# A change to a kernel

A Trainium2 kernel in raw Bass. Each change is traced through the code before it is run; then its result is given, and at the end why.

## The inputs

From the reference program:

~~~python
kernel_name = 'mk_adaln_d1_jaxref_r8_c681f4'
~~~

The reference program's inputs, by name, type and shape:

~~~text
L0_attn_x: float32 [8, 512, 128]
L0_attn_w_qkv: float32 [384, 128]
L0_attn_w_out: float32 [128, 128]
L0_attn_b_out: float32 [128]
L0_ffn_k0: bool [256, 512]
L0_ffn_k1: bool [512, 512]
L0_ffn_k2: bool [512, 128]
L0_ffn_s0: float32 []
L0_ffn_s1: float32 []
L0_ffn_s2: float32 []
L0_c: float32 [8, 128]
L0_wmod: float32 [128, 768]
~~~

## The kernel

This version passes the check below. Parts that the changes do not touch are left out, as marked.

~~~python
from contextlib import ExitStack
import numpy as np
import concourse.bass as bass
from concourse import mybir
F32 = mybir.dt.float32
BF16 = mybir.dt.bfloat16
U8 = mybir.dt.uint8
ALU = mybir.AluOpType
ACT = mybir.ActivationFunctionType
AX_X = mybir.AxisListType.X
P = 128
B = 8
S = 512
D = 128
H = 16
HD = D // H
QUAD = 4
NQ = H // QUAD
TB = S // P
HALF = 2 * S
F = 512
KC = F // P
PARTS = 3
NROW = PARTS * PARTS * HD
MROW = 96
EPS = 1e-5
TWO_ONES = float(np.array([0x3F803F80], np.uint32).view(np.float32)[0])
E_DMAS = PARTS + 1
SCALE = HD ** -0.5
FIRST = -1
PATHS = "VVDDVVAAVAVDVAAD"
P_RING = 8
F_RING = 2
LAG = 2
def before(kinds, n):
    return sum(PATHS[m] in kinds for m in range(n + 1))
N_A = before("A", H - 1)
N_V = before("V", H - 1)
N_P = N_A + N_V
assert N_P % 2 == 0
CHUNKS = 4
assert CHUNKS == KC == TB
def short(name, off, step, place=0, point="e"):
    return name, off, [(step, place, CHUNKS)], (step, point)
def long_(name, off, step):
    return name, off, [(step, 0, CHUNKS // 2), (step, 1, CHUNKS // 2)], (step + 1, "s")
MISC = [
# ... lines 48 to 52 left out
MISC_LAST = {
# ... lines 54 to 60 left out
            long_("y", -2, 8)],
}
EVENTS = {
    "den_ln": (7, 1), "den_exp": (8, 0), "att": (8, 1, "pool"), "st2": (13, 0), "mv2": (14, 0), "rs2_ln": (14, 1),
    "rs2_exp": (15, 0), "x1n": (15, 0, "pool"), "w2g": (11, 1), "wog": (5, 1), "xbg": (7, 1),
}
EVENTS_LAST = {
    B - 1: {"st2": (10, 0), "mv2": (10, 1), "rs2_ln": (11, 0), "rs2_exp": (11, 0), "x1n": (11, 1, "dve"), "w2g": (6, 1)},
    B: {"den_ln": (7, 0), "den_exp": (7, 1), "att": (8, 0, "dve"), "st2": (8, 1), "mv2": (9, 0), "rs2_ln": (9, 0),
        "rs2_exp": (9, 0), "x1n": (9, 0, "dve"), "w2g": (6, 1)},
    B + 1: {"w2g": (5, 1)},
}
def is_first(b):
    return isinstance(b, int) and b == FIRST
def misc_of(b):
    return MISC_LAST.get(b, MISC) if isinstance(b, int) else MISC
def event(b, name):
    return EVENTS_LAST.get(b, {}).get(name, EVENTS[name]) if isinstance(b, int) else EVENTS[name]
def live(beta):
    return not isinstance(beta, int) or 0 <= beta < B
def adaln_block(nc, x, w_qkv, w_out, b_out, k0, k1, k2, s0, s1, s2, c, wmod, out):
    x_t = x.rearrange("b (t p) d -> p (b t) d", p=P)
    parts_q = nc.dram_tensor("parts_q", (NQ, PARTS, QUAD * HD, S), BF16, kind="Internal").ap()
    parts_k = nc.dram_tensor("parts_k", (NQ, PARTS, QUAD * HD, S), BF16, kind="Internal").ap()
    gate_rows = nc.dram_tensor("gate_rows", (B, 3 * D), F32, kind="Internal").ap()
    out_t = out.rearrange("b (t p) d -> p (b t) d", p=P)
    with ExitStack() as ctx:
        def sb(name, shape, dt=F32):
            return ctx.enter_context(nc.sbuf_tensor(name, shape, dt))
        def sem(name):
            return ctx.enter_context(nc.semaphore(name))
        Z = ctx.enter_context(nc.psum_tensor("Z", [P, 2, HALF], F32))
        SA = ctx.enter_context(nc.psum_tensor("SA", [P, 2, S], F32))
        OP = ctx.enter_context(nc.psum_tensor("OP", [P, S], F32))
        MB = ctx.enter_context(nc.psum_tensor("MB", [P, S], F32))
        QH = sb("QH", [P, H, S], BF16)
        KH = sb("KH", [P, H, S], BF16)
        prob = sb("prob", [P, P_RING, TB * S])
        cub = sb("cub", [P, F_RING, 2, HALF])
        sq = sb("sq", [P, 2, HALF])
        zc = sb("zc", [P, 2, S])
        Vq = sb("Vq", [P, TB, H, HD, 2])
        Vn = sb("Vn", [P, TB, H, HD])
        SQ = sb("SQ", [P, PARTS, S], BF16)
        SK = sb("SK", [P, PARTS, S], BF16)
        rem = sb("rem", [P, 2, S])
        mx = sb("mx", [P, 2, QUAD * TB])
        ms = sb("ms", [QUAD * TB, P])
        mrem = sb("mrem", [QUAD * TB, P])
        mp = sb("mp", [QUAD * TB, PARTS, P], BF16)
        OT = sb("OT", [P, 2, S])
        nd = sb("nd", [P, 2, S])
        num, den = nd[:, 0, :], nd[:, 1, :]
# ... lines 114 to 123 left out
        x1n = sb("x1n", [P, TB, D])
        h2T = sb("h2T", [P, S])
        hid = [sb("hid0", [P, KC, S]), sb("hid1", [P, KC, S])]
# ... lines 127 to 136 left out
        sv = sb("sv", [P, 3])
        st1 = sb("st1", [P, TB, 6])
        mv1 = sb("mv1", [P, TB, 2])
        rs1 = sb("rs1", [P, TB])
        st2 = sb("st2", [P, TB, 6])
        mv2 = sb("mv2", [P, TB, 2])
        rs2 = sb("rs2", [P, TB])
        epst = sb("epst", [P, 1])
        stage = prob[:, 0, :]
        w_rows = stage[:, 0:4 * D].rearrange("p (k d) -> p k d", k=4)
        wm = stage[:, 512:512 + 6 * D]
        csil = stage[:, 1296:1296 + B]
# ... lines 149 to 168 left out
        s_eps = sem("s_eps")
# ... lines 170 to 188 left out
        s_parts = {n: sem("s_parts_" + n) for n in "qk"}
        s_z = sem("s_z")
        s_sq = sem("s_sq")
        s_za = sem("s_za")
        s_zv = sem("s_zv")
        s_cv = sem("s_cv")
        s_q1 = sem("s_q1")
        s_cp = sem("s_cp")
        s_ln = sem("s_ln")
        s_p = sem("s_p")
        s_pv = sem("s_pv")
        s_a = sem("s_a")
# ... lines 201 to 206 left out
        s_ot = sem("s_ot")
        s_gat = [sem(f"s_gat{g}") for g in range(2)]
        s_vq = sem("s_vq")
        s_one = sem("s_one")
        s_made = {m[0]: sem("made_" + m[0]) for m in MISC}
        s_taken = {m[0]: sem("taken_" + m[0]) for m in MISC}
# ... lines 213 to 217 left out
        s_xb = sem("s_xb")
        s_st1 = sem("s_st1")
        s_mv1 = sem("s_mv1")
        s_ln1 = sem("s_ln1")
        s_rs1 = sem("s_rs1")
        s_xn = sem("s_xn")
        s_st2 = sem("s_st2")
        s_mv2 = sem("s_mv2")
        s_ln2 = sem("s_ln2")
        s_rs2 = sem("s_rs2")
        s_x1n = sem("s_x1n")
        s_x1k = sem("s_x1k")
        s_dln = sem("s_dln")
        s_dinv = sem("s_dinv")
        s_att = sem("s_att")
        s_out = sem("s_out")
        def need(eng, s, n):
            if not isinstance(n, int) or n > 0:
                eng.wait_ge(s, n)
        def apart(eng, b):
            if not isinstance(b, int):
                eng.sem_inc(s_apart)
        def z_taken(eng, b, n, h):
            need(eng, s_cv, 2 * H * b + 2 * n + h + 1)
            if h == 0 and PATHS[n] == "A":
                need(eng, s_za, b * N_A + before("A", n))
            if h == 0 and PATHS[n] == "V":
                need(eng, s_zv, b * N_V + before("V", n))
        def cubic_ready(eng, b, n, h):
            need(eng, s_cv, 2 * H * b + 2 * n + h + 1)
            if h == 0 and PATHS[n] != "D":
                need(eng, s_cp, b * N_P + before("AV", n))
        def of_vector(n, h):
            return slice(S if h == 0 and PATHS[n] != "D" else 0, HALF)
        def quad_before(b, n):
            return (b, n // QUAD + 1) if n // QUAD < NQ - 1 else (b + 1, 0)
        tail = [(b, i) for b in (B - 1, B, B + 1) for i, m in enumerate(misc_of(b))
                if b > B - 1 or m[2][0][0] > 8]
        BANKS = 3
        def bank_of(b, i):
            if is_first(b) and misc_of(b)[i][0] == "k":
                return SA[:, 0, :], None
            if not isinstance(b, int) or (b, i) not in tail:
                return MB[:, :], None
            k = tail.index((b, i))
            return (SA[:, k % BANKS - 1, :] if k % BANKS else MB[:, :]), k
        def products_at(b, n, points):
            return [(name, b + off, bank_of(b, i)[0]) for i, (name, off, _, (step, point)) in enumerate(misc_of(b))
                    if step == n and point in points and live(b + off)]
        def logits_bank(b, beta, h, qt):
            pair = (TB * h + qt) // 2
            if is_first(b) and pair % 3:
                return Z[:, pair % 3 - 1, :].rearrange("p (t s) -> p t s", t=2)
            return SA
        def batches(body):
            def run(eng):
                for b in range(FIRST, 3):
                    body(b)
                with eng.Fori(3, B - 2) as b:
                    body(b)
                for b in range(B - 2, B + 2):
                    body(b)
            return run
        def col(i, b):
            return mod[:, i, bass.ds(b, 1)]
# ... lines 283 to 302 left out
        def misc_prev(b, i):
            while True:
                i, b = (i - 1, b) if i else (len(misc_of(b - 1)) - 1, b - 1)
                name, off = misc_of(b)[i][:2]
                if live(b + off):
                    return name, b + off
                if isinstance(b, int) and b < -2:
                    return None
# ... lines 311 to 377 left out
        def pe_batch(pe, b):
# ... lines 379 to 415 left out
            def maxima_across(n):
                beta, g = quad_before(b, n)
                if n % QUAD or not live(beta):
                    return
                follows = n != 8 or live(b + 1)
                pe.wait_ge(s_mx, TB * H * beta + TB * QUAD * (g + 1) + (2 if follows else 0))
                nc.tensor.transpose(SA[0:QUAD * TB, 1, 0:P], mx[:, g % 2, :], ident[:, :]).then_inc(s_mt, 1)
            def with_v(n):
# ... lines 424 to 432 left out
                for j in range(QUAD):
                    hh = QUAD * g + j
                    mm = nc.tensor.matmul(OP[32 * j:32 * j + 2 * HD, :], Vq[:, tb, hh, :, :].rearrange("p d a -> p (d a)"),
                                          prob[:, hh % P_RING, tb * S:(tb + 1) * S],
                                          start=(tb == 0), stop=(tb == TB - 1), skip_group_check=True)
                mm.then_inc(s_pv, 1)
            for n in range(H):
                logits(n, (0, 1))
# ... lines 441 to 447 left out
                scores(b, n + 1, 1)
        def misc_at(pe, b, n, place):
            for i, (_, _, pieces, _) in enumerate(misc_of(b)):
                done = 0
                for step, where, count in pieces:
                    if (step, where) == (n, place):
                        misc_product(pe, b, i, range(done, done + count))
                    done += count
        @block.tensor
        def _(pe):
            pe_setup(pe)
            batches(lambda b: pe_batch(pe, b))(nc.tensor)
        def act_setup(act):
            nc.scalar.preload_act_table_set("natural_log_exp_and_others")
            act.wait_ge(ld_c, 16)
            nc.scalar.activation(c_exp, c_rows, ACT.Exp, scale=-1.0).then_inc(s_cexp, 1)
            act.wait_ge(s_eps, 1)
            act.wait_ge(s_mv1, 1)
            nc.scalar.activation(rs1[:, :], mv1[:, :, 1], ACT.Ln, bias=epst[:, 0:1]).then_inc(s_ln1, 1)
            act.wait_ge(s_ln1, 1)
            nc.scalar.activation(rs1[:, :], rs1[:, :], ACT.Exp, scale=-0.5).then_inc(s_rs1, 1)
            act.wait_ge(s_mod, 3)
        def act_batch(act, b):
            def from_z(n, h):
                if not live(b):
                    return
                i = 2 * H * b + 2 * n + h
                need(act, s_z, i + 1)
                if h == 0 and PATHS[n] == "A":
                    k = before("AV", n) - 1
                    need(act, s_cp, b * N_P + k - 1)
                    nc.scalar.activation(zc[:, k % 2, :], Z[:, h, 0:S], ACT.Copy).then_inc(s_za, 1)
                part = of_vector(n, h)
                need(act, s_cv, i - 1)
                nc.scalar.activation(sq[:, h, part], Z[:, h, part], ACT.Square).then_inc(s_sq, 1)
            def log_of(n):
                beta, m = (b, n - 1) if n else (b - 1, H - 1)
                if live(beta):
                    cubic_ready(act, beta, m, 0)
                    cubic_ready(act, beta, m, 1)
                    nc.scalar.activation(cub[:, m % F_RING], cub[:, m % F_RING], ACT.Ln, scale=-1.0,
                                         bias=2.0).then_inc(s_ln, 1)
            def exp_of(n):
                beta, m = (b, n - 1) if n else (b - 1, H - 1)
                if live(beta):
                    need(act, s_ln, H * beta + m + 1)
                    if isinstance(beta, int) and beta == 0 and m == 0:
                        act.wait_ge(s_wts, 2)
                        act.wait_ge(s_W0, 2)
                        act.wait_ge(s_gw, 16)
                    need(act, s_pv, QUAD * (NQ * beta + m // QUAD - 1))
                    nc.scalar.activation(prob[:, m % P_RING, :], cub[:, m % F_RING].rearrange("p a n -> p (a n)"),
                                         ACT.Exp, scale=-1.0).then_inc(s_p, 1)
            def misc(n, place):
                def at(step, where, beta):
                    return (n, place) == (step, where) and live(beta)
                for name, beta, bank in products_at(b, n, "sme") if place else ():
                    if name == "hT":
                        act.wait_ge(s_made["hT"], beta + 1)
                        need(act, s_made["v"], beta)
                        nc.scalar.activation(hT[:, :], bank, ACT.Identity, scale=col(1, beta), bias=col(0, beta))\
                            .then_inc(s_taken["hT"], 1)
                    if name in "qk" and is_first(b):
                        act.wait_ge(s_made[name], beta + 1)
                        nc.scalar.activation((SQ if name == "q" else SK)[:, 0, :], bank, ACT.Copy,
                                             scale=SCALE if name == "q" else 1.0).then_inc(s_part1, 1)
                    if name == "h2T":
                        act.wait_ge(s_made["h2T"], beta + 1)
                        need(act, s_made["l0_3"], beta)
                        nc.scalar.activation(h2T[:, :], bank, ACT.Identity, scale=col(3, beta), bias=col(2, beta))\
                            .then_inc(s_taken["h2T"], 1)
                if at(*event(b, "den_ln"), b - 1):
                    for g in range(2):
                        act.wait_ge(s_gat[g], b * (NQ // 2) * QUAD * 16)
                    nc.scalar.activation(den, den, ACT.Ln).then_inc(s_dln, 1)
                if at(*event(b, "den_exp"), b - 1):
                    act.wait_ge(s_dln, b)
                    nc.scalar.activation(den, den, ACT.Exp, scale=-1.0).then_inc(s_dinv, 1)
                if at(9, 0, b + 2):
                    act.wait_ge(s_mv1, b + 3)
                    need(act, s_xn, b + 2)
                    nc.scalar.activation(rs1[:, :], mv1[:, :, 1], ACT.Ln, bias=epst[:, 0:1]).then_inc(s_ln1, 1)
                if at(9, 1, b + 2):
                    act.wait_ge(s_ln1, b + 3)
                    nc.scalar.activation(rs1[:, :], rs1[:, :], ACT.Exp, scale=-0.5).then_inc(s_rs1, 1)
                if at(*event(b, "rs2_ln"), b - 1):
                    act.wait_ge(s_mv2, b)
                    need(act, s_x1n, b - 1)
                    nc.scalar.activation(rs2[:, :], mv2[:, :, 1], ACT.Ln, bias=epst[:, 0:1]).then_inc(s_ln2, 1)
                if at(*event(b, "rs2_exp"), b - 1):
                    act.wait_ge(s_ln2, b)
                    nc.scalar.activation(rs2[:, :], rs2[:, :], ACT.Exp, scale=-0.5).then_inc(s_rs2, 1)
            for n in range(H):
                from_z(n, 0)
                log_of(n)
                misc(n, 0)
                from_z(n, 1)
                exp_of(n)
                misc(n, 1)
        @block.scalar
        def _(act):
            act_setup(act)
            batches(lambda b: act_batch(act, b))(nc.scalar)
        def dve_setup(dve):
            nc.vector.memset(epst[:, :], EPS).then_inc(s_eps, 1)
            dve.wait_ge(s_xa, 16)
            for t in range(TB):
                bn = nc.vector.bn_stats(st1[:, t, :], xa[:, t, :])
            bn.then_inc(s_st1, 1)
            dve.wait_ge(s_st1, 1)
            for t in range(TB):
                bn = nc.vector.bn_aggr(mv1[:, t, :], st1[:, t, :])
            bn.then_inc(s_mv1, 1)
            dve.wait_ge(s_cexp, 1)
            nc.vector.tensor_scalar(c_exp, c_exp, 1.0, None, ALU.add).then_inc(s_silu, 1)
            dve.wait_ge(s_silu, 1)
            nc.vector.reciprocal(c_inv, c_exp).then_inc(s_silu, 1)
            dve.wait_ge(s_silu, 2)
            nc.vector.tensor_tensor(c_sil, c_rows, c_inv, ALU.mult).then_inc(s_silu, 1)
            dve.wait_ge(s_rs1, 1)
            for t in range(TB):
                last = nc.vector.tensor_scalar(xn[:, t, :], xa[:, t, :], mv1[:, t, 0:1], rs1[:, t:t + 1],
                                               ALU.subtract, ALU.mult)
            last.then_inc(s_xn, 1)
            dve.wait_ge(s_csT, 1)
            nc.vector.tensor_copy(csil, MB[:, 0:B]).then_inc(s_csil, 1)
            dve.wait_ge(s_wT, 1)
            for i, w in enumerate((wq, wk)):
                nc.vector.tensor_copy(w[:, :].rearrange("p (g d j) -> p g d j", g=NQ, d=HD),
                                      SA[:, 0, i * D:(i + 1) * D].rearrange("p (g j d) -> p g d j", g=NQ, d=HD))
            nc.vector.tensor_copy(wv[:, :], SA[:, 0, 2 * D:3 * D])
            nc.vector.tensor_copy(wo[:, :], SA[:, 0, 3 * D:4 * D]).then_inc(s_wcp, 1)
            dve.wait_ge(s_modp, 1)
            M4 = MB[:, 64:64 + 4 * B].rearrange("p (i b) -> p i b", i=4)
            nc.vector.tensor_copy(mod[:, :, :], M4).then_inc(s_mod, 1)
            dve.wait_ge(s_mod, 1)
            for i in (1, 3):
                nc.vector.tensor_scalar(mod[:, i, :], mod[:, i, :], 1.0, None, ALU.add).then_inc(s_mod, 1)
        def dve_gates(dve):
            dve.wait_ge(s_gatep, 1)
            nc.vector.tensor_copy(g_in, SA[0:B, 1, 0:2 * D]).then_inc(s_gate, 1)
            dve.wait_ge(s_gate, 1)
            nc.vector.tensor_scalar(g_sign, g_in, 0.0, 2.0, ALU.is_ge, ALU.mult)
            nc.vector.tensor_scalar(g_abs, g_in, -1.0, None, ALU.mult).then_inc(s_gate, 1)
            dve.wait_ge(s_gate, 2)
            nc.vector.tensor_tensor(g_abs, g_abs, g_in, ALU.max).then_inc(s_gate, 1)
            dve.wait_ge(s_gate, 3)
            nc.vector.tensor_scalar(g_abs, g_abs, 0.25, None, ALU.max)
            nc.vector.tensor_scalar(g_sign, g_sign, -1.0, None, ALU.add).then_inc(s_gate, 1)
            dve.wait_ge(s_gate, 4)
            nc.vector.tensor_tensor(g_sign, g_sign, g_abs, ALU.mult).then_inc(s_gate, 1)
# ... lines 599 to 602 left out
            nc.vector.tensor_scalar(g_row[:, 2 * D:3 * D], g_sign[:, D:2 * D], sv[0:B, 2:3], None, ALU.mult)\
                .then_inc(s_gate, 1)
            nc.vector.tensor_scalar(sv[:, 0:2], sv[:, 0:2], 2.0, None, ALU.mult).then_inc(s_sv, 1)
            nc.vector.memset(OP[:, :], 0.0)
            dve.wait_ge(s_sv, 1)
# ... lines 608 to 611 left out
        def dve_batch(dve, b):
            def from_z(n, h):
                if not live(b):
                    return
                if h == 0 and PATHS[n] == "V":
                    k = before("AV", n) - 1
                    need(dve, s_z, 2 * H * b + 2 * n + 1)
                    need(dve, s_cp, b * N_P + k - 1)
                    nc.vector.tensor_copy(zc[:, k % 2, :], Z[:, h, 0:S]).then_inc(s_zv, 1)
                need(dve, s_sq, 2 * H * b + 2 * n + h + 1)
                need(dve, s_p, H * b + n + 1 - F_RING)
                part = of_vector(n, h)
                nc.vector.scalar_tensor_tensor(cub[:, n % F_RING, h, part], sq[:, h, part], 3.0, Z[:, h, part],
                                               ALU.add, ALU.mult).then_inc(s_cv, 1)
            def maxima(n, qts):
                beta, g = (b, n // QUAD + 2) if n < 8 else (b + 1, n // QUAD - 2)
                if not live(beta):
                    return
                j = n % QUAD
                i = TB * H * beta + TB * (QUAD * g + j) + qts[0]
                need(dve, s_a, i + len(qts))
                if j == 0 and qts[0] == 0:
                    need(dve, s_mt, NQ * beta + g - 1)
                nc.vector.tensor_reduce(mx[:, g % 2, j * TB + qts[0]:j * TB + qts[-1] + 1],
                                        logits_bank(b, beta, QUAD * g + j, qts[0])[:, qts[0] % 2:qts[-1] % 2 + 1, :],
                                        AX_X, ALU.max).then_inc(s_mx, len(qts))
            def take_maxima(n):
                beta, g = quad_before(b, n)
                if n % QUAD or not live(beta):
                    return
                i = NQ * beta + g
                dve.wait_ge(s_mt, i + 1)
                need(dve, s_mp, 4 * i)
                nc.vector.tensor_scalar(ms[:, :], SA[0:QUAD * TB, 1, 0:P], -1.0, -1.0, ALU.mult, ALU.add)\
                    .then_inc(s_ms, 1)
            def relu_of(name, beta, bank):
                layer, m = int(name[1]), int(name[3])
                dve.wait_ge(s_made[name], beta + 1)
                last = "l1_3" if layer == 0 else "y"
                if m == 0:
                    need(dve, s_made[last], beta)
                nc.vector.tensor_scalar(hid[layer][:, m, :], bank, sv[:, layer:layer + 1], 0.0, ALU.mult, ALU.max)\
                    .then_inc(s_taken[name], 1)
            def misc(n, place):
                def at(step, where, beta):
                    return (n, place) == (step, where) and live(beta)
                if n % QUAD == (LAG + QUAD - 1) % QUAD and place == 1:
                    q = (n - LAG) // QUAD - 1
                    beta, g = (b, q) if q >= 0 else (b - 1, q + NQ)
                    if live(beta):
                        i = NQ * beta + g
                        dve.wait_ge(s_pv, QUAD * (i + 1))
                        need(dve, s_gat[g % 2], (2 * beta + g // 2) * QUAD * 16)
                        nc.vector.tensor_copy(OT[:, g % 2, :], OP[:, :]).then_inc(s_ot, 1)
                if at(6, 0, b + 2):
                    dve.wait_ge(s_xa, 16 * (b + 3))
                    for t in range(TB):
                        bn = nc.vector.bn_stats(st1[:, t, :], xa[:, t, :])
                    bn.then_inc(s_st1, 1)
                if at(7, 1, b + 2):
                    dve.wait_ge(s_st1, b + 3)
                    need(dve, s_xn, b + 2)
                    apart(dve, b)
                    for t in range(TB):
                        bn = nc.vector.bn_aggr(mv1[:, t, :], st1[:, t, :])
                    bn.then_inc(s_mv1, 1)
                if at(*event(b, "st2"), b - 1):
                    dve.wait_ge(s_taken["x1"], b)
                    for t in range(TB):
                        bn = nc.vector.bn_stats(st2[:, t, :], x1[:, t, :])
                    bn.then_inc(s_st2, 1)
                if at(*event(b, "mv2"), b - 1):
                    dve.wait_ge(s_st2, b)
                    need(dve, s_x1n, b - 1)
                    apart(dve, b)
                    for t in range(TB):
                        bn = nc.vector.bn_aggr(mv2[:, t, :], st2[:, t, :])
                    bn.then_inc(s_mv2, 1)
                if at(*event(b, "att")[:2], b - 1) and event(b, "att")[2] == "dve":
                    dve.wait_ge(s_dinv, b)
                    nc.vector.tensor_tensor(num, num, den, ALU.mult).then_inc(s_att, 1)
                if at(*event(b, "x1n")[:2], b - 1) and event(b, "x1n")[2] == "dve":
                    dve.wait_ge(s_rs2, b)
                    need(dve, s_made["h2T"], b - 1)
                    for t in range(TB):
                        last = nc.vector.tensor_scalar(x1n[:, t, :], x1[:, t, :], mv2[:, t, 0:1], rs2[:, t:t + 1],
                                                       ALU.subtract, ALU.mult)
                    last.then_inc(s_x1n, 1)
            def take_products(b, n, point):
                for name, beta, bank in products_at(b, n, point):
                    bank4 = bank.rearrange("p (t d) -> p t d", t=TB)
                    if name in "qk":
                        i = "qk".index(name)
                        need(dve, s_part3, 2 * (beta - 1) + i + 1)
                        if is_first(b):
                            dve.wait_ge(s_part1, i + 1)
                            nc.vector.scalar_tensor_tensor(rem[:, i, :], bank, (SCALE, 1.0)[i], (SQ, SK)[i][:, 0, :],
                                                           ALU.mult, ALU.subtract).then_inc(s_taken[name], 1)
                        else:
                            dve.wait_ge(s_made[name], beta + 1)
                            nc.vector.tensor_scalar(rem[:, i, :], bank, (SCALE, 1.0)[i], None, ALU.mult)\
                                .then_inc(s_taken[name], 1)
                    elif name[0] == "l":
                        relu_of(name, beta, bank)
                    elif name == "x1":
                        dve.wait_ge(s_made["x1"], beta + 1)
                        dve.wait_ge(s_xbg, beta + 1)
                        need(dve, s_x1k, beta)
                        need(dve, s_x1n, beta)
                        nc.vector.tensor_tensor(x1[:, :, :], bank4, xb[:, :, :], ALU.add).then_inc(s_taken["x1"], 1)
                    elif name == "v":
                        dve.wait_ge(s_made["v"], beta + 1)
                        need(dve, s_vq, NQ * beta)
                        nc.vector.tensor_copy(Vn[:, :, :, :].rearrange("p t h d -> p t (h d)"), bank4)\
                            .then_inc(s_taken["v"], 1)
                    elif name == "y":
                        dve.wait_ge(s_made["y"], beta + 1)
                        need(dve, s_x1k, beta + 1)
                        need(dve, s_out, 16 * beta)
                        nc.vector.tensor_tensor(y[:, :, :], bank4, x1k[:, :, :], ALU.add).then_inc(s_taken["y"], 1)
            for n in range(H):
                from_z(n, 0)
                if n == 0 and isinstance(b, int) and b == B:
                    take_products(b - 1, H, "s")
                take_products(b, n, "s")
                maxima(n, (0, 1))
                take_products(b, n, "m")
# ... lines 739 to 751 left out
        def _(dve):
            dve_setup(dve)
            batches(lambda b: dve_batch(dve, b))(nc.vector)
        def pool_setup(pool):
            nc.gpsimd.memset(ident[:, :], 0.0).then_inc(s_id, 1)
            pool.wait_ge(s_id, 1)
            nc.gpsimd.affine_select(out=ident[:, :], in_=ident[:, :], compare_op=ALU.not_equal, fill=1.0, base=0,
                                    pattern=[[-1, P]], channel_multiplier=1).then_inc(s_id, 1)
            for t in (QH, KH):
                nc.gpsimd.memset(t[:, :, :].bitcast(F32), 0.0).then_inc(s_one, 1)
            pool.wait_ge(s_one, 2)
            nc.gpsimd.memset(KH[MROW:MROW + PARTS, :, :].bitcast(F32), TWO_ONES).then_inc(s_one, 1)
            pool.wait_ge(s_one, 3)
            nc.gpsimd.memset(Vq[:, :, :, :, :], 1.0).then_inc(s_one, 1)
            pool.wait_ge(ld_k, 3 * 16)
            nc.gpsimd.tensor_scalar(W1[:, :, :], k1u, 2.0, -1.0, ALU.mult, ALU.add).then_inc(s_wts, 1)
            nc.gpsimd.tensor_scalar(W2[:, :, :], k2u, 2.0, -1.0, ALU.mult, ALU.add).then_inc(s_wts, 1)
        def pool_batch(pool, b):
            def from_z(n):
                if not live(b) or PATHS[n] == "D":
                    return
                k = before("AV", n) - 1
                if PATHS[n] == "A":
                    need(pool, s_za, b * N_A + before("A", n))
                else:
                    need(pool, s_zv, b * N_V + before("V", n))
                need(pool, s_p, H * b + n + 1 - F_RING)
                zz, cc = zc[:, k % 2, :], cub[:, n % F_RING, 0, 0:S]
                nc.gpsimd.tensor_tensor(cc, zz, zz, ALU.mult).then_inc(s_q1, 1)
                need(pool, s_q1, 2 * (b * N_P + k) + 1)
                apart(pool, b)
                nc.gpsimd.tensor_scalar(cc, cc, 1.0, 3.0, ALU.mult, ALU.add).then_inc(s_q1, 1)
                need(pool, s_q1, 2 * (b * N_P + k) + 2)
                nc.gpsimd.tensor_tensor(cc, cc, zz, ALU.mult).then_inc(s_cp, 1)
            def normalise(beta, src, mv, rs, dst, s_rs, s_free, s_done, free):
                pool.wait_ge(s_rs, beta + 1)
                need(pool, s_free, free)
                apart(pool, beta)
                for t in range(TB):
                    last = nc.gpsimd.tensor_scalar(dst[:, t, :], src[:, t, :], mv[:, t, 0:1], rs[:, t:t + 1],
                                                   ALU.subtract, ALU.mult)
                last.then_inc(s_done, 1)
            def v_in(beta, g):
                if live(beta):
                    i = NQ * beta + g
                    pool.wait_ge(s_taken["v"], beta + 1)
                    need(pool, s_pv, QUAD * (i + 1 - NQ))
                    apart(pool, beta)
                    hs = slice(QUAD * g, QUAD * (g + 1))
                    nc.gpsimd.tensor_copy(Vq[:, :, hs, :, 0], Vn[:, :, hs, :]).then_inc(s_vq, 1)
            def misc(n, place):
                def at(step, where, beta):
                    return (n, place) == (step, where) and live(beta)
                for i, (step, dst) in enumerate(((2, SQ), (3, SK))):
                    if at(step, 0, b + 1):
                        k = 2 * (b + 1) + i + 1
                        pool.wait_ge(s_taken["qk"[i]], b + 2)
                        if not is_first(b):
                            need(pool, s_parts["qk"[i]], (b + 1) * PARTS * 16)
# ... lines 811 to 850 left out
                if at(*event(b, "wog"), b - 1):
                    pool.wait_ge(s_gA, 16 * b)
                    need(pool, s_made["x1"], b - 1)
                    nc.gpsimd.tensor_tensor(woG[:, :], wo[:, :], gA[:, 0:D], ALU.mult).then_inc(s_wog, 1)
                if at(*event(b, "xbg"), b - 1):
                    pool.wait_ge(s_xb, 16 * b)
# ... lines 857 to 861 left out
                if at(0, 0, b - 2) :
                    pool.wait_ge(s_taken["x1"], b - 1)
                    need(pool, s_taken["y"], b - 2)
                    apart(pool, b)
                    nc.gpsimd.tensor_scalar(x1k[:, :, :], x1[:, :, :], 1.0, 0.0, ALU.mult, ALU.add).then_inc(s_x1k, 1)
                if at(*event(b, "x1n")[:2], b - 1) and event(b, "x1n")[2] == "pool":
                    normalise(b - 1, x1, mv2, rs2, x1n, s_rs2, s_made["h2T"], s_x1n, b - 1)
# ... lines 869 to 873 left out
                    v_in(b + 1, 0)
                    v_in(b + 1, 1)
            for n in range(H):
                from_z(n)
                misc(n, 0)
                misc(n, 1)
        @block.gpsimd
        def _(pool):
            pool_setup(pool)
            batches(lambda b: pool_batch(pool, b))(nc.gpsimd)
        def sp_setup(sp):
            sp.dma_start(xa[:, :, :], x_t[:, 0:TB, :]).then_inc(s_xa, 16)
            sp.dma_start(c_rows, c).then_inc(ld_c, 16)
            sp.dma_start(w_rows[:, 0:3, :], w_qkv.rearrange("(k p) d -> p k d", p=P)).then_inc(ld_w, 16)
            sp.dma_start(wm, wmod).then_inc(ld_w, 16)
            sp.dma_start(w_rows[:, 3, :], w_out).then_inc(ld_w, 16)
            for i, s in enumerate((s0, s1, s2)):
                sp.dma_start(sv[:, i:i + 1], s.partition_broadcast(P)).then_inc(ld_s, 16)
            sp.dma_start(bo8, b_out.partition_broadcast(B)).then_inc(ld_s, 16)
            sp.dma_start(k0u, k0.rearrange("(a p) n -> p a n", p=P)).then_inc(ld_k, 16)
            sp.dma_start(k1u, k1.rearrange("(a p) n -> p a n", p=P)).then_inc(ld_k, 16)
            sp.dma_start(k2u, k2.rearrange("(a p) n -> p a n", p=P)).then_inc(ld_k, 16)
        def sp_need(sp, b, s, n):
            need(sp, s, n)
            apart(sp, b)
# ... lines 899 to 958 left out
        def _(sp):
            sp_setup(sp)
            batches(lambda b: sp_batch(sp, b))(nc.sync)
            sp.wait_ge(s_out, 16 * B)
_INS = ["L0_attn_x", "L0_attn_w_qkv", "L0_attn_w_out", "L0_attn_b_out", "L0_ffn_k0", "L0_ffn_k1", "L0_ffn_k2",
        "L0_ffn_s0", "L0_ffn_s1", "L0_ffn_s2", "L0_c", "L0_wmod"]
def kernel(**inputs):
# ... lines 966 to 970 left out
    for name in _INS:
# ... lines 972 to 975 left out
        args.append(nc.dram_tensor(name, a.shape, mybir.dt.from_np(a.dtype), kind="ExternalInput").ap())
    out = nc.dram_tensor("out", (B, S, D), F32, kind="ExternalOutput").ap()
# ... lines 978 to 981 left out
~~~

## The check

Each version is built for the chip and then run in the instruction-level simulator with its race detector on. The run must end, and the outputs must be finite and agree with the reference within bounds. A version can fail by a data race, a semaphore race, a deadlock, NaN or inf, wrong values, a read of memory that it has not written, or a refusal by the build. The simulator fills memory that was never written with NaN and refuses most reads of bytes that still belong to an earlier tile.

## Change 1, to the kernel above

~~~diff
--- before.py
+++ after.py
@@ -7,6 +7,7 @@
 U8 = mybir.dt.uint8
 ALU = mybir.AluOpType
 ACT = mybir.ActivationFunctionType
+RSQRT = ACT.Abs_reciprocal_sqrt
 AX_X = mybir.AxisListType.X
 P = 128
 B = 8
@@ -28,16 +29,19 @@
 E_DMAS = PARTS + 1
 SCALE = HD ** -0.5
 FIRST = -1
-PATHS = "VVDDVVAAVAVDVAAD"
+F_RING = 3
 P_RING = 8
-F_RING = 2
+ON_POOL = "PPPPPAPPPPAPPPPA"
+BEHIND = 2
 LAG = 2
-def before(kinds, n):
-    return sum(PATHS[m] in kinds for m in range(n + 1))
-N_A = before("A", H - 1)
-N_V = before("V", H - 1)
-N_P = N_A + N_V
-assert N_P % 2 == 0
+ROOT = -0.5960716379833215
+MAX_SHIFT = -(1.0 - ROOT)
+SQ_SHIFT = -1.5 * ROOT
+CUB_ADD = 3.0 + 0.75 * ROOT * ROOT
+def squares(kind, n):
+    return ON_POOL[:n + 1].count(kind)
+N_P = squares("P", H - 1)
+N_A = squares("A", H - 1)
 CHUNKS = 4
 assert CHUNKS == KC == TB
 def short(name, off, step, place=0, point="e"):
@@ -61,13 +65,13 @@
             long_("y", -2, 8)],
 }
 EVENTS = {
-    "den_ln": (7, 1), "den_exp": (8, 0), "att": (8, 1, "pool"), "st2": (13, 0), "mv2": (14, 0), "rs2_ln": (14, 1),
-    "rs2_exp": (15, 0), "x1n": (15, 0, "pool"), "w2g": (11, 1), "wog": (5, 1), "xbg": (7, 1),
+    "den_sq": (7, 1), "den_inv": (8, 0), "att": (8, 1, "pool"), "st2": (13, 0), "mv2": (14, 0), "rs2": (14, 1),
+    "x1n": (15, 0, "pool"), "w2g": (11, 1), "wog": (5, 1), "xbg": (7, 1),
 }
 EVENTS_LAST = {
-    B - 1: {"st2": (10, 0), "mv2": (10, 1), "rs2_ln": (11, 0), "rs2_exp": (11, 0), "x1n": (11, 1, "dve"), "w2g": (6, 1)},
-    B: {"den_ln": (7, 0), "den_exp": (7, 1), "att": (8, 0, "dve"), "st2": (8, 1), "mv2": (9, 0), "rs2_ln": (9, 0),
-        "rs2_exp": (9, 0), "x1n": (9, 0, "dve"), "w2g": (6, 1)},
+    B - 1: {"st2": (10, 0), "mv2": (10, 1), "rs2": (11, 0), "x1n": (11, 1, "dve"), "w2g": (6, 1)},
+    B: {"den_sq": (7, 0), "den_inv": (7, 1), "att": (8, 0, "dve"), "st2": (8, 1), "mv2": (9, 0), "rs2": (9, 0),
+        "x1n": (9, 0, "dve"), "w2g": (6, 1)},
     B + 1: {"w2g": (5, 1)},
 }
 def is_first(b):
@@ -98,7 +102,6 @@
         prob = sb("prob", [P, P_RING, TB * S])
         cub = sb("cub", [P, F_RING, 2, HALF])
         sq = sb("sq", [P, 2, HALF])
-        zc = sb("zc", [P, 2, S])
         Vq = sb("Vq", [P, TB, H, HD, 2])
         Vn = sb("Vn", [P, TB, H, HD])
         SQ = sb("SQ", [P, PARTS, S], BF16)
@@ -142,6 +145,7 @@
         mv2 = sb("mv2", [P, TB, 2])
         rs2 = sb("rs2", [P, TB])
         epst = sb("epst", [P, 1])
+        shift = sb("shift", [P, 1])
         stage = prob[:, 0, :]
         w_rows = stage[:, 0:4 * D].rearrange("p (k d) -> p k d", k=4)
         wm = stage[:, 512:512 + 6 * D]
@@ -189,12 +193,9 @@
         s_parts = {n: sem("s_parts_" + n) for n in "qk"}
         s_z = sem("s_z")
         s_sq = sem("s_sq")
-        s_za = sem("s_za")
-        s_zv = sem("s_zv")
         s_cv = sem("s_cv")
-        s_q1 = sem("s_q1")
-        s_cp = sem("s_cp")
-        s_ln = sem("s_ln")
+        s_fp = sem("s_fp")
+        s_fa = sem("s_fa")
         s_p = sem("s_p")
         s_pv = sem("s_pv")
         s_a = sem("s_a")
@@ -218,16 +219,14 @@
         s_xb = sem("s_xb")
         s_st1 = sem("s_st1")
         s_mv1 = sem("s_mv1")
-        s_ln1 = sem("s_ln1")
         s_rs1 = sem("s_rs1")
         s_xn = sem("s_xn")
         s_st2 = sem("s_st2")
         s_mv2 = sem("s_mv2")
-        s_ln2 = sem("s_ln2")
         s_rs2 = sem("s_rs2")
         s_x1n = sem("s_x1n")
         s_x1k = sem("s_x1k")
-        s_dln = sem("s_dln")
+        s_dsq = sem("s_dsq")
         s_dinv = sem("s_dinv")
         s_att = sem("s_att")
         s_out = sem("s_out")
@@ -239,16 +238,6 @@
                 eng.sem_inc(s_apart)
         def z_taken(eng, b, n, h):
             need(eng, s_cv, 2 * H * b + 2 * n + h + 1)
-            if h == 0 and PATHS[n] == "A":
-                need(eng, s_za, b * N_A + before("A", n))
-            if h == 0 and PATHS[n] == "V":
-                need(eng, s_zv, b * N_V + before("V", n))
-        def cubic_ready(eng, b, n, h):
-            need(eng, s_cv, 2 * H * b + 2 * n + h + 1)
-            if h == 0 and PATHS[n] != "D":
-                need(eng, s_cp, b * N_P + before("AV", n))
-        def of_vector(n, h):
-            return slice(S if h == 0 and PATHS[n] != "D" else 0, HALF)
         def quad_before(b, n):
             return (b, n // QUAD + 1) if n // QUAD < NQ - 1 else (b + 1, 0)
         tail = [(b, i) for b in (B - 1, B, B + 1) for i, m in enumerate(misc_of(b))
@@ -461,11 +450,10 @@
             nc.scalar.preload_act_table_set("natural_log_exp_and_others")
             act.wait_ge(ld_c, 16)
             nc.scalar.activation(c_exp, c_rows, ACT.Exp, scale=-1.0).then_inc(s_cexp, 1)
+            nc.scalar.preload_act_table_set("abs_reciprocal_sqrt_and_small")
             act.wait_ge(s_eps, 1)
             act.wait_ge(s_mv1, 1)
-            nc.scalar.activation(rs1[:, :], mv1[:, :, 1], ACT.Ln, bias=epst[:, 0:1]).then_inc(s_ln1, 1)
-            act.wait_ge(s_ln1, 1)
-            nc.scalar.activation(rs1[:, :], rs1[:, :], ACT.Exp, scale=-0.5).then_inc(s_rs1, 1)
+            nc.scalar.activation(rs1[:, :], mv1[:, :, 1], RSQRT, bias=epst[:, 0:1]).then_inc(s_rs1, 1)
             act.wait_ge(s_mod, 3)
         def act_batch(act, b):
             def from_z(n, h):
@@ -473,31 +461,54 @@
                     return
                 i = 2 * H * b + 2 * n + h
                 need(act, s_z, i + 1)
-                if h == 0 and PATHS[n] == "A":
-                    k = before("AV", n) - 1
-                    need(act, s_cp, b * N_P + k - 1)
-                    nc.scalar.activation(zc[:, k % 2, :], Z[:, h, 0:S], ACT.Copy).then_inc(s_za, 1)
-                part = of_vector(n, h)
                 need(act, s_cv, i - 1)
-                nc.scalar.activation(sq[:, h, part], Z[:, h, part], ACT.Square).then_inc(s_sq, 1)
-            def log_of(n):
-                beta, m = (b, n - 1) if n else (b - 1, H - 1)
+                nc.scalar.activation(sq[:, h, :], Z[:, h, :], ACT.Square, bias=shift[:, 0:1]).then_inc(s_sq, 1)
+            def behind(n):
+                return (b, n - BEHIND) if n >= BEHIND else (b - 1, H + n - BEHIND)
+            def square_of(n):
+                beta, m = behind(n)
+                if live(beta) and ON_POOL[m] == "A":
+                    need(act, s_cv, 2 * (H * beta + m + 1))
+                    nc.scalar.activation(cub[:, m % F_RING], cub[:, m % F_RING], ACT.Square).then_inc(s_fa, 1)
+            def prob_of(n):
+                beta, m = behind(n)
                 if live(beta):
-                    cubic_ready(act, beta, m, 0)
-                    cubic_ready(act, beta, m, 1)
-                    nc.scalar.activation(cub[:, m % F_RING], cub[:, m % F_RING], ACT.Ln, scale=-1.0,
-                                         bias=2.0).then_inc(s_ln, 1)
-            def exp_of(n):
-                beta, m = (b, n - 1) if n else (b - 1, H - 1)
-                if live(beta):
-                    need(act, s_ln, H * beta + m + 1)
+                    if ON_POOL[m] == "A":
+                        need(act, s_fa, N_A * beta + squares("A", m))
+                    else:
+                        need(act, s_fp, N_P * beta + squares("P", m))
                     if isinstance(beta, int) and beta == 0 and m == 0:
                         act.wait_ge(s_wts, 2)
                         act.wait_ge(s_W0, 2)
                         act.wait_ge(s_gw, 16)
                     need(act, s_pv, QUAD * (NQ * beta + m // QUAD - 1))
                     nc.scalar.activation(prob[:, m % P_RING, :], cub[:, m % F_RING].rearrange("p a n -> p (a n)"),
-                                         ACT.Exp, scale=-1.0).then_inc(s_p, 1)
+                                         RSQRT).then_inc(s_p, 1)
+            def relus(n, points):
+                if n == 0 and points[0] == "s" and isinstance(b, int) and b == B:
+                    for name, beta, bank in products_at(b - 1, H, "s"):
+                        if name[0] == "l":
+                            relu_of(name, beta, bank)
+                for name, beta, bank in products_at(b, n, points):
+                    if name[0] == "l":
+                        relu_of(name, beta, bank)
+            def relu_of(name, beta, bank):
+                layer, m = int(name[1]), int(name[3])
+                act.wait_ge(s_made[name], beta + 1)
+                last = "l1_3" if layer == 0 else "y"
+                if m == 0:
+                    need(act, s_made[last], beta)
+                nc.scalar.activation(hid[layer][:, m, :], bank, ACT.Relu, scale=sv[:, layer:layer + 1])\
+                    .then_inc(s_taken[name], 1)
+            def take_numerators(n):
+                if n % QUAD == (LAG + QUAD - 1) % QUAD:
+                    q = (n - LAG) // QUAD - 1
+                    beta, g = (b, q) if q >= 0 else (b - 1, q + NQ)
+                    if live(beta):
+                        i = NQ * beta + g
+                        act.wait_ge(s_pv, QUAD * (i + 1))
+                        need(act, s_gat[g % 2], (2 * beta + g // 2) * QUAD * 16)
+                        nc.scalar.activation(OT[:, g % 2, :], OP[:, :], ACT.Copy).then_inc(s_ot, 1)
             def misc(n, place):
                 def at(step, where, beta):
                     return (n, place) == (step, where) and live(beta)
@@ -516,40 +527,38 @@
                         need(act, s_made["l0_3"], beta)
                         nc.scalar.activation(h2T[:, :], bank, ACT.Identity, scale=col(3, beta), bias=col(2, beta))\
                             .then_inc(s_taken["h2T"], 1)
-                if at(*event(b, "den_ln"), b - 1):
+                if at(*event(b, "den_sq"), b - 1):
                     for g in range(2):
                         act.wait_ge(s_gat[g], b * (NQ // 2) * QUAD * 16)
-                    nc.scalar.activation(den, den, ACT.Ln).then_inc(s_dln, 1)
-                if at(*event(b, "den_exp"), b - 1):
-                    act.wait_ge(s_dln, b)
-                    nc.scalar.activation(den, den, ACT.Exp, scale=-1.0).then_inc(s_dinv, 1)
+                    nc.scalar.activation(den, den, ACT.Square).then_inc(s_dsq, 1)
+                if at(*event(b, "den_inv"), b - 1):
+                    act.wait_ge(s_dsq, b)
+                    nc.scalar.activation(den, den, RSQRT).then_inc(s_dinv, 1)
                 if at(9, 0, b + 2):
                     act.wait_ge(s_mv1, b + 3)
                     need(act, s_xn, b + 2)
-                    nc.scalar.activation(rs1[:, :], mv1[:, :, 1], ACT.Ln, bias=epst[:, 0:1]).then_inc(s_ln1, 1)
-                if at(9, 1, b + 2):
-                    act.wait_ge(s_ln1, b + 3)
-                    nc.scalar.activation(rs1[:, :], rs1[:, :], ACT.Exp, scale=-0.5).then_inc(s_rs1, 1)
-                if at(*event(b, "rs2_ln"), b - 1):
+                    nc.scalar.activation(rs1[:, :], mv1[:, :, 1], RSQRT, bias=epst[:, 0:1]).then_inc(s_rs1, 1)
+                if at(*event(b, "rs2"), b - 1):
                     act.wait_ge(s_mv2, b)
                     need(act, s_x1n, b - 1)
-                    nc.scalar.activation(rs2[:, :], mv2[:, :, 1], ACT.Ln, bias=epst[:, 0:1]).then_inc(s_ln2, 1)
-                if at(*event(b, "rs2_exp"), b - 1):
-                    act.wait_ge(s_ln2, b)
-                    nc.scalar.activation(rs2[:, :], rs2[:, :], ACT.Exp, scale=-0.5).then_inc(s_rs2, 1)
+                    nc.scalar.activation(rs2[:, :], mv2[:, :, 1], RSQRT, bias=epst[:, 0:1]).then_inc(s_rs2, 1)
             for n in range(H):
                 from_z(n, 0)
-                log_of(n)
+                square_of(n)
+                relus(n, "sm")
                 misc(n, 0)
                 from_z(n, 1)
-                exp_of(n)
+                prob_of(n)
+                relus(n, "e")
+                take_numerators(n)
                 misc(n, 1)
         @block.scalar
         def _(act):
             act_setup(act)
             batches(lambda b: act_batch(act, b))(nc.scalar)
         def dve_setup(dve):
-            nc.vector.memset(epst[:, :], EPS).then_inc(s_eps, 1)
+            nc.vector.memset(epst[:, :], EPS)
+            nc.vector.memset(shift[:, :], SQ_SHIFT).then_inc(s_eps, 1)
             dve.wait_ge(s_xa, 16)
             for t in range(TB):
                 bn = nc.vector.bn_stats(st1[:, t, :], xa[:, t, :])
@@ -613,15 +622,9 @@
             def from_z(n, h):
                 if not live(b):
                     return
-                if h == 0 and PATHS[n] == "V":
-                    k = before("AV", n) - 1
-                    need(dve, s_z, 2 * H * b + 2 * n + 1)
-                    need(dve, s_cp, b * N_P + k - 1)
-                    nc.vector.tensor_copy(zc[:, k % 2, :], Z[:, h, 0:S]).then_inc(s_zv, 1)
                 need(dve, s_sq, 2 * H * b + 2 * n + h + 1)
                 need(dve, s_p, H * b + n + 1 - F_RING)
-                part = of_vector(n, h)
-                nc.vector.scalar_tensor_tensor(cub[:, n % F_RING, h, part], sq[:, h, part], 3.0, Z[:, h, part],
+                nc.vector.scalar_tensor_tensor(cub[:, n % F_RING, h, :], sq[:, h, :], CUB_ADD, Z[:, h, :],
                                                ALU.add, ALU.mult).then_inc(s_cv, 1)
             def maxima(n, qts):
                 beta, g = (b, n // QUAD + 2) if n < 8 else (b + 1, n // QUAD - 2)
@@ -642,27 +645,11 @@
                 i = NQ * beta + g
                 dve.wait_ge(s_mt, i + 1)
                 need(dve, s_mp, 4 * i)
-                nc.vector.tensor_scalar(ms[:, :], SA[0:QUAD * TB, 1, 0:P], -1.0, -1.0, ALU.mult, ALU.add)\
+                nc.vector.tensor_scalar(ms[:, :], SA[0:QUAD * TB, 1, 0:P], -1.0, MAX_SHIFT, ALU.mult, ALU.add)\
                     .then_inc(s_ms, 1)
-            def relu_of(name, beta, bank):
-                layer, m = int(name[1]), int(name[3])
-                dve.wait_ge(s_made[name], beta + 1)
-                last = "l1_3" if layer == 0 else "y"
-                if m == 0:
-                    need(dve, s_made[last], beta)
-                nc.vector.tensor_scalar(hid[layer][:, m, :], bank, sv[:, layer:layer + 1], 0.0, ALU.mult, ALU.max)\
-                    .then_inc(s_taken[name], 1)
             def misc(n, place):
                 def at(step, where, beta):
                     return (n, place) == (step, where) and live(beta)
-                if n % QUAD == (LAG + QUAD - 1) % QUAD and place == 1:
-                    q = (n - LAG) // QUAD - 1
-                    beta, g = (b, q) if q >= 0 else (b - 1, q + NQ)
-                    if live(beta):
-                        i = NQ * beta + g
-                        dve.wait_ge(s_pv, QUAD * (i + 1))
-                        need(dve, s_gat[g % 2], (2 * beta + g // 2) * QUAD * 16)
-                        nc.vector.tensor_copy(OT[:, g % 2, :], OP[:, :]).then_inc(s_ot, 1)
                 if at(6, 0, b + 2):
                     dve.wait_ge(s_xa, 16 * (b + 3))
                     for t in range(TB):
@@ -711,8 +698,6 @@
                             dve.wait_ge(s_made[name], beta + 1)
                             nc.vector.tensor_scalar(rem[:, i, :], bank, (SCALE, 1.0)[i], None, ALU.mult)\
                                 .then_inc(s_taken[name], 1)
-                    elif name[0] == "l":
-                        relu_of(name, beta, bank)
                     elif name == "x1":
                         dve.wait_ge(s_made["x1"], beta + 1)
                         dve.wait_ge(s_xbg, beta + 1)
@@ -731,8 +716,6 @@
                         nc.vector.tensor_tensor(y[:, :, :], bank4, x1k[:, :, :], ALU.add).then_inc(s_taken["y"], 1)
             for n in range(H):
                 from_z(n, 0)
-                if n == 0 and isinstance(b, int) and b == B:
-                    take_products(b - 1, H, "s")
                 take_products(b, n, "s")
                 maxima(n, (0, 1))
                 take_products(b, n, "m")
@@ -767,22 +750,12 @@
             nc.gpsimd.tensor_scalar(W1[:, :, :], k1u, 2.0, -1.0, ALU.mult, ALU.add).then_inc(s_wts, 1)
             nc.gpsimd.tensor_scalar(W2[:, :, :], k2u, 2.0, -1.0, ALU.mult, ALU.add).then_inc(s_wts, 1)
         def pool_batch(pool, b):
-            def from_z(n):
-                if not live(b) or PATHS[n] == "D":
-                    return
-                k = before("AV", n) - 1
-                if PATHS[n] == "A":
-                    need(pool, s_za, b * N_A + before("A", n))
-                else:
-                    need(pool, s_zv, b * N_V + before("V", n))
-                need(pool, s_p, H * b + n + 1 - F_RING)
-                zz, cc = zc[:, k % 2, :], cub[:, n % F_RING, 0, 0:S]
-                nc.gpsimd.tensor_tensor(cc, zz, zz, ALU.mult).then_inc(s_q1, 1)
-                need(pool, s_q1, 2 * (b * N_P + k) + 1)
-                apart(pool, b)
-                nc.gpsimd.tensor_scalar(cc, cc, 1.0, 3.0, ALU.mult, ALU.add).then_inc(s_q1, 1)
-                need(pool, s_q1, 2 * (b * N_P + k) + 2)
-                nc.gpsimd.tensor_tensor(cc, cc, zz, ALU.mult).then_inc(s_cp, 1)
+            def square_of(n):
+                beta, m = (b, n - 1) if n else (b - 1, H - 1)
+                if live(beta) and ON_POOL[m] == "P":
+                    need(pool, s_cv, 2 * (H * beta + m + 1))
+                    ff = cub[:, m % F_RING].rearrange("p a n -> p (a n)")
+                    nc.gpsimd.tensor_tensor(ff, ff, ff, ALU.mult).then_inc(s_fp, 1)
             def normalise(beta, src, mv, rs, dst, s_rs, s_free, s_done, free):
                 pool.wait_ge(s_rs, beta + 1)
                 need(pool, s_free, free)
@@ -874,8 +847,8 @@
                     v_in(b + 1, 0)
                     v_in(b + 1, 1)
             for n in range(H):
-                from_z(n)
                 misc(n, 0)
+                square_of(n)
                 misc(n, 1)
         @block.gpsimd
         def _(pool):
~~~

### Trace

1. The diff in order.
 - `RSQRT = ACT.Abs_reciprocal_sqrt`: a new function name.
 - Constants: `F_RING` goes 2 to 3, `PATHS` is replaced by `ON_POOL`, and `BEHIND = 2`, `ROOT`, `MAX_SHIFT`, `SQ_SHIFT`, `CUB_ADD` are new.
 - `EVENTS`: `den_ln`/`den_exp` become `den_sq`/`den_inv`, and `rs2_ln`/`rs2_exp` become `rs2`.
 - Buffers: `zc` removed, `shift` [P,1] added, `cub` gains a third slot.
 - Semaphores: `s_za`, `s_zv`, `s_q1`, `s_cp`, `s_ln`, `s_ln1`, `s_ln2`, `s_dln` go; `s_fp`, `s_fa`, `s_dsq` come.
 - `z_taken` keeps only `s_cv`.
 - Scalar: a second table set; Square over all of `Z[:, h, :]`; `square_of`, `prob_of`, `relus` and `take_numerators`.
 - Vector: `epst` and `shift` share one increment; the cubic is written over the whole half; relus and OT copies leave.
 - GpSimd: `from_z` is replaced by `square_of`, one head behind, placed after `misc(n, 0)`.

2. The arithmetic. The old value is 1/(2 - z^3 - 3z) with z = logit - max - 1. With r = 0.59607, r^3 + 3r = 0.2118 + 1.7882 = 2, so r is the root. For u = z - r the cubic is u((u + 1.5r)^2 + 3 + 0.75r^2). `MAX_SHIFT` is -1.596, `SQ_SHIFT` is +0.894 and `CUB_ADD` is 3 + 0.75r^2, all matching. At u = -1.596 the value is -6, matching the old 2 + 1 + 3. The result never reaches zero, so squaring and RSQRT gives 1/|f|. The formula is right.

3. Is `shift` written before it is read? `nc.vector.memset(shift[:, :], SQ_SHIFT).then_inc(s_eps, 1)` follows the `epst` memset on the Vector queue, which the Trainium skill describes as strict FIFO. Scalar does `act.wait_ge(s_eps, 1)` in setup, before any batch. `shift` carries the increment itself, so it is covered directly. The `epst` memset relies on the earlier instruction of that queue finishing first.

4. Table sets. `c_exp` uses Exp under the first set; after that every printed function is Square, Copy, Identity, Relu or RSQRT. Whether the named set holds all of these is not shown, though the skill says cheap functions appear in every set as filler.

5. Space. `cub` grows by 2 * 1024 * 4 = 8192 bytes, `zc` frees 4096, and `shift` is tiny: net about 4 KiB per partition. The other tile declarations are partly left out, so the total cannot be formed.

6. `sq` and `Z` reuse. Scalar `need(act, s_cv, i - 1)` means the cubic i-2, the last reader of `sq[:, h]`, is done. The cubic of (n, h) waits for `s_sq`, so `s_cv` also covers Scalar's read of `Z`. With the `zc` copies gone, the shortened `z_taken` loses nothing.

7. The `cub` ring. The slot is `n % F_RING`, with n from 0 to 15 restarting every batch. With 2 slots, 16 % 2 = 0 and the rotation was continuous. With 3 slots, 16 % 3 = 1. Slots: head 13 uses 1, head 14 uses 2, head 15 uses 0; the next batch's head 0 uses 0 again. Question: does the Vector wait cover this?

8. Vector wait: `need(dve, s_p, H * b + n + 1 - F_RING)`.
 - Batch 0, head 0: 1 - 3 = -2, no wait, and no earlier user.
 - Middle of batch 0, head 8: waits `s_p` >= 6, so heads 0 to 5 are done; head 5 had slot 2, as head 8 does. Correct.
 - Batch 1, head 0: waits `s_p` >= 16 + 1 - 3 = 14, so heads 0 to 13 of batch 0 are done. The last user of slot 0 is head 15, needing 16. Not covered.
 - Batch 1, heads 1 and 2: wait for 15 and 16; slots 1 and 2 last held heads 13 and 14, so both are covered.

9. Does another line order head 15 before head 0's write? `ON_POOL[15]` is "A", so Scalar squares it. With `BEHIND = 2`, `behind(1)` gives `(b - 1, 15)`: Scalar does `square_of(1)` and `prob_of(1)` for it in the next batch's step 1. Before that square Scalar issues `from_z(0, 0)`, `from_z(0, 1)` and `from_z(1, 0)`.
 - Vector's write to `cub[:, 0, 0, :]` in batch 1 needs `s_sq` >= 33, met by `from_z(0, 0)`, and `s_p` >= 14.
 - Scalar's `from_z(1, 0)` has i = 34 and waits `s_cv` >= 33: that very write must finish first.
 So the first half of head 15 is always overwritten before being squared. This is ordered, and gives wrong data.

10. The second half. Vector's write to `cub[:, 0, 1, :]` needs `s_sq` >= 34 and `s_p` >= 14; it brings `s_cv` to 34. Scalar's in-place square of head 15 covers both halves and waits only `s_cv` >= 32, with 33 already inherited. Nothing printed makes it wait for 34, nor makes Vector wait for `s_fa` or for `s_p` 16. The `s_z` wait comes through `scores`, which is partly left out, so that one order might exist by an unseen line.

11. Another pair on the same bytes. GpSimd `square_of(1)` handles head 0 of batch 1, "P", with `need(pool, s_cv, 2 * (16 + 0 + 1))` = 34, and writes slot 0 in place. Scalar's head-15 square and its `prob_of(1)` read of slot 0 are gated by `s_cv`, `s_fa` and `s_pv`. GpSimd waits for neither `s_fa` nor `s_p` here, and Scalar does not wait for GpSimd's `s_fp` before this. Two engines touch `cub[:, 0]`, at least one writing, with no semaphore between them. This pair does not depend on the hidden PE lines.

12. Remaining places. `take_numerators(5)` wants quad 3 of the previous batch, heads 12 to 15, all issued to `prob` by step 1, so Scalar does not wait on its own later work. `den_sq` at (7, 1) comes after the n = 5 OT copy. `rs1` moves to one step guarded by `s_mv1` and `s_xn`. `relu_of` keeps its waits under Scalar. No cycle shows.

13. Forecast. The ring of 3 does not divide 16 heads, so from batch 1 on head 0 reuses head 15's slot under a wait two heads short. Wrong values would follow too, but the unordered Scalar, Vector and GpSimd accesses to `cub[:, 0]` are met during the run, where the race detector should stop it, before outputs are compared.

Verdict before the run: it fails with a data race (chance of passing: 3 in 100).

### Result

The version failed with a data race.

~~~text
RaceCondition: Single-core race (core 0)
READ(cub) without proper synchronization with prior op WRITE(cub) which is DVE instruction #155, but this READ is only synchronized with DVE instructions through #153.
Prior Instruction I-4553 : DVE TensorScalarPtr wait:S[s_p]>=14 out=[dt.float32@cub_set+1024:[[6144, 128], [1, 1024]]] in=[dt.float32@sq_set+1024:[[2048, 128], [1, 1024]], 3.2664760482060897, dt.float32@Z_set+1024:[[2048, 128], [1, 1024]]] op0=AluOpType.add reverse0=False op1=AluOpType.mult reverse1=False apply_transpose=False is_tensor_scalar_addr=False is_scalar_tensor_tensor=True is_tensor_tensor_scan=False negate_second_output=False  update:S[s_cv]++1
Current Instruction I-3025 : ACT Activation wait:S[s_cv]>=32 out=[dt.float32@cub_set:[[6144, 128], [1, 2048]]] in=[dt.float32@cub_set:[[6144, 128], [1, 2048]], 0, 1, 0] func=ActivationFunctionType.Square  update:S[s_fa]++1
~~~

## Trying a fix

Steps 9 and 10 found it: DVE #155, I-4553, writes `cub_set+1024` after `s_p` 14, while ACT I-3025 reads slot 0 after `s_cv` 32, covered through #153. Slots need sixteen-head periodicity; a bare wait for 16 would deadlock against `from_z(1, 0)`.

~~~diff
--- before.py
+++ after.py
@@ -35,4 +35,8 @@
 BEHIND = 2
 LAG = 2
+def cub_slot(n):
+    return 1 if n == H - 1 else n % F_RING
+def cub_back(n):
+    return next(d for d in range(1, H + 1) if cub_slot((n - d) % H) == cub_slot(n))
 ROOT = -0.5960716379833215
 MAX_SHIFT = -(1.0 - ROOT)
@@ -470,5 +474,5 @@
                 if live(beta) and ON_POOL[m] == "A":
                     need(act, s_cv, 2 * (H * beta + m + 1))
-                    nc.scalar.activation(cub[:, m % F_RING], cub[:, m % F_RING], ACT.Square).then_inc(s_fa, 1)
+                    nc.scalar.activation(cub[:, cub_slot(m)], cub[:, cub_slot(m)], ACT.Square).then_inc(s_fa, 1)
             def prob_of(n):
                 beta, m = behind(n)
@@ -483,5 +487,5 @@
                         act.wait_ge(s_gw, 16)
                     need(act, s_pv, QUAD * (NQ * beta + m // QUAD - 1))
-                    nc.scalar.activation(prob[:, m % P_RING, :], cub[:, m % F_RING].rearrange("p a n -> p (a n)"),
+                    nc.scalar.activation(prob[:, m % P_RING, :], cub[:, cub_slot(m)].rearrange("p a n -> p (a n)"),
                                          RSQRT).then_inc(s_p, 1)
             def relus(n, points):
@@ -546,9 +550,9 @@
                 from_z(n, 0)
                 square_of(n)
-                relus(n, "sm")
+                relus(n, "s")
                 misc(n, 0)
                 from_z(n, 1)
                 prob_of(n)
-                relus(n, "e")
+                relus(n, "me")
                 take_numerators(n)
                 misc(n, 1)
@@ -624,6 +628,6 @@
                     return
                 need(dve, s_sq, 2 * H * b + 2 * n + h + 1)
-                need(dve, s_p, H * b + n + 1 - F_RING)
-                nc.vector.scalar_tensor_tensor(cub[:, n % F_RING, h, :], sq[:, h, :], CUB_ADD, Z[:, h, :],
+                need(dve, s_p, H * b + n + 1 - cub_back(n))
+                nc.vector.scalar_tensor_tensor(cub[:, cub_slot(n), h, :], sq[:, h, :], CUB_ADD, Z[:, h, :],
                                                ALU.add, ALU.mult).then_inc(s_cv, 1)
             def maxima(n, qts):
@@ -755,5 +759,5 @@
                 if live(beta) and ON_POOL[m] == "P":
                     need(pool, s_cv, 2 * (H * beta + m + 1))
-                    ff = cub[:, m % F_RING].rearrange("p a n -> p (a n)")
+                    ff = cub[:, cub_slot(m)].rearrange("p a n -> p (a n)")
                     nc.gpsimd.tensor_tensor(ff, ff, ff, ALU.mult).then_inc(s_fp, 1)
             def normalise(beta, src, mv, rs, dst, s_rs, s_free, s_done, free):
~~~

Heads 13, 15 and next head 1 share slot 1; heads 0 and 2 reuse slots from 12 and 14. `cub_back` waits for exactly those users. Space stays at three slots. The distance-two waits at heads 15 and 1 risk a cycle through unseen product placements. Untested table contents and other hazards hidden by the first race remain. Chance of passing: 77 in 100.

The patched version passed the check.

The run confirms that the slot table with `cub_back` removes the race within three slots; the patched version was not run on a chip. It cures the fault. It gives up part of the third slot's slack, since heads 15 and 1 wait for the head two before. Moving the `m` relus after `prob_of` rests on a guess at left-out placements and was not tested alone. "Slots need sixteen-head periodicity" does not name what was missing: the failing `n % F_RING`, restarted each batch, already repeats every sixteen heads. The patch adds a slot for head 0 other than head 15's, and waits counted to each slot's last user.

## Why change 1 failed

The rule comes from the code: a reuse wait must count up to the last user of the slot that is written. A wait that runs on across batches while the slot index restarts does so only if the two agree at the seam. The old `F_RING = 2` divides 16, which protected these lines.

A chip would be harmed: the first half of head 15 is overwritten, in order, before it is squared.

The trace in hindsight. Steps 7 to 10 decided it, and step 10's pair is the one reported.

Step 11 is false as worded: "Scalar does not wait for GpSimd's `s_fp` before this". `prob_of(0)` waits `s_fp` >= 13, for head 14. GpSimd's square of batch 1 head 0 is the 14th, so the conclusion stands on the printed lines. That second pair was not reported, and `pool_batch` is partly left out. The patched version lacks it: head 15 has slot 1 and the next head slot 0.

The message settles step 10's doubt that an unseen `scores` line might order the halves. The patched version keeps the table set and the third slot and passed, which settles steps 4 and 5 for this check. Step 13's wrong values were not seen, since the race ended the run.

To carry over. When a ring's length changes, check that it divides the count after which the slot index restarts, or count each reuse wait to the last user of its slot, as `cub_back` does, and check that this user can finish before the wait. Otherwise a reuse wait computed from a continuous count can, at the seam, free a different slot from the one written.
